# A change to a kernel

A Trainium2 kernel in raw Bass. Each change is traced through the code before it is run; then its result is given, and at the end why.

## The inputs

From the reference program:

~~~python
kernel_name = 'mk_vit_tower_cls_d4_tok_img1024_r4_820176'
~~~

The reference program's inputs, by name, type and shape:

~~~text
x: float32 [32, 3, 128, 128]
cls_tok: float32 [1, 1, 256]
L0_tok_W: float32 [256, 768]
L0_tok_b: float32 [256]
L0_attn_w_qkv: float32 [3072, 256]
L0_attn_w_proj: float32 [256, 1024]
L0_attn_b_proj: float32 [256]
L0_ffn_w1: float32 [256, 1024]
L0_ffn_b1: float32 [1024]
L0_ffn_w2: float32 [1024, 256]
L0_ffn_b2: float32 [256]
L1_attn_ln_gamma: float32 [256]
L1_attn_ln_beta: float32 [256]
L1_attn_w_qkv: float32 [3072, 256]
L1_attn_w_out: float32 [256, 1024]
L1_attn_b_out: float32 [256]
L1_ffn_Wg: float32 [256, 8]
L1_ffn_W1: float32 [8, 256, 512]
L1_ffn_W2: float32 [8, 256, 512]
L1_ffn_W3: float32 [8, 512, 256]
L2_attn_w_disp: float32 [256, 256]
L2_attn_b_disp: float32 [256]
L2_attn_w_val: float32 [256, 256]
L2_attn_b_val: float32 [256]
L2_attn_rel_pos_emb: float32 [32, 16]
L2_attn_w_state: float32 [16, 16]
L2_attn_b_state: float32 [16]
L2_attn_w_strain: float32 [16, 16]
L2_attn_b_strain: float32 [16]
L2_attn_w_state_i: float32 [16, 16]
L2_attn_w_state_j: float32 [16, 16]
L2_attn_w_pos: float32 [16, 16]
L2_attn_w_bond_out: float32 [16, 1]
L2_attn_b_bond_out: float32 [1]
L2_attn_w_damage: float32 [16, 16]
L2_attn_b_damage: float32 [16]
L2_attn_w_damage_out: float32 [16, 1]
L2_attn_b_damage_out: float32 [1]
L2_attn_w_cproj: float32 [256, 256]
L2_attn_b_cproj: float32 [256]
L2_ffn_wg: float32 [256, 16]
L2_ffn_bg: float32 [16]
L2_ffn_w1: float32 [16, 256, 64]
L2_ffn_b1: float32 [16, 64]
L2_ffn_w2: float32 [16, 64, 256]
L2_ffn_b2: float32 [16, 256]
L2_ffn_gamma: float32 [256]
L2_ffn_beta: float32 [256]
L3_attn_W_attn: float32 [256, 768]
L3_attn_b_attn: float32 [768]
L3_attn_W_proj: float32 [256, 256]
L3_attn_b_proj: float32 [256]
L3_ffn_Wg: float32 [256, 8]
L3_ffn_bg: float32 [8]
L3_ffn_W1: float32 [8, 256, 256]
L3_ffn_b1: float32 [8, 256]
L3_ffn_W2: float32 [8, 256, 256]
L3_ffn_b2: float32 [8, 256]
~~~

## The kernel

This version passes the check below. Parts that the changes do not touch are left out, as marked.

~~~python
import concourse.bass as bass
from concourse import mybir
from contextlib import ExitStack
f32 = mybir.dt.float32
bf16 = mybir.dt.bfloat16
i32 = mybir.dt.int32
ACT = mybir.ActivationFunctionType
ALU = mybir.AluOpType
AX = mybir.AxisListType
B, NPATCH, S, D = 32, 64, 65, 256
T = B * S
KC = D // 128
GS = 4
GT = GS * S
NG = B // GS
FT = 416
NF = T // FT
HEADS = 16
DH = 64
INNER = HEADS * DH
# ... lines 21 to 41 left out
def layernorm(nc, k, src, dst, affine=None, loads=None, twice=False, onto=None):
# ... lines 43 to 45 left out
    def spread(t):
        at = 4 + 2 * (t % 2)
        return k.PS[:, at:at + 2, 0:2 * Q]
# ... lines 49 to 52 left out
    with ExitStack() as st:
# ... lines 54 to 100 left out
        def _(act):
            def shift(t):
                act.wait_ge(k.normed, t + 1)
                for c in range(KC):
                    nc.scalar.activation(dst[:, c, cols[t]], dst[:, c, cols[t]], ACT.Identity, scale=affine[:, c:c + 1],
                                         bias=affine[:, KC + c:KC + c + 1]).then_inc(k.shifted, 1)
# ... lines 107 to 135 left out
        def _(dve):
            def pair(t):
                nc.vector.tensor_tensor(XA[:, t], src[:, 0, cols[t]], src[:, 1, cols[t]], ALU.add).then_inc(k.paired, 1)
            pair(0)
            pair(1)
            for t in range(NF + 1):
                if t + 2 < NF:
                    pair(t + 2)
# ... lines 144 to 164 left out
            if onto is not None:
                for t in range(NF):
                    if t < ON_POOL:
                        dve.wait_ge(k.shifted, KC * (t + 1))
# ... lines 169 to 172 left out
def tokens(nc, k):
    with ExitStack() as st:
# ... lines 175 to 201 left out
            nc.gpsimd.memset(k.EPS[:, 1:2], 0.25).then_inc(k.consts, 1)
            nc.gpsimd.memset(k.EPS[:, 2:3], -MAGIC).then_inc(k.consts, 1)
            nc.gpsimd.memset(k.EPS[:, 3:4], -HALF).then_inc(k.consts, 1)
            nc.gpsimd.memset(k.EPS[:, 4:5], -QK8 * HALF).then_inc(k.consts, 1)
            nc.gpsimd.memset(k.EPS[:, 5:6], -SMAGIC).then_inc(k.consts, 1)
            nc.gpsimd.memset(k.EPS[:, 6:7], 0.25 - SMAGIC).then_inc(k.consts, 1)
            nc.gpsimd.memset(k.EPS[:, 7:8], LN_EPS * LN_EPS).then_inc(k.consts, 1)
            nc.gpsimd.memset(k.ZEROS[:, :], 0.0).then_inc(k.consts, 1)
        @block.tensor
        def _(pe):
            for g in range(NG):
                pe.wait_ge(k.patch[g], 16)
                for m in range(KC):
                    if g == 0:
                        pe.wait_ge(k.tok_w[m], 16)
                    n = g * KC + m
                    if n >= 4:
                        pe.wait_ge(k.evicted, n - 3)
                    for j in range(6):
                        mm = nc.tensor.matmul(k.ps[n % 4][:, 0:G], WT[:, j, m * 128:(m + 1) * 128],
                                              P[:, j, g * G:(g + 1) * G], start=(j == 0), stop=(j == 5))
                    mm.then_inc(k.filled, 1)
        @block.scalar
        def _(act):
            act.wait_ge(k.tok_b, 32)
            for g in range(NG):
                for m in range(KC):
                    n = g * KC + m
                    act.wait_ge(k.filled, n + 1)
                    nc.scalar.activation(Hs[:, m, g * GS:(g + 1) * GS, 1:S],
                                         k.ps[n % 4][:, 0:G].rearrange("p (b s) -> p b s", s=NPATCH),
                                         ACT.Identity, bias=k.TOKB[:, m:m + 1]).then_inc(k.evicted, 1)
        @block.vector
        def _(dve):
            nc.vector.memset(k.PICK[:, :, :], 0.0).then_inc(k.copied, 1)
            dve.wait_ge(k.copied, 1)
            for b in range(4):
                nc.vector.memset(k.PICK[32 * b:32 * b + 1, b % 2, :], 1.0).then_inc(k.copied, 1)
            dve.wait_ge(k.tok_b, 32)
            for m in range(KC):
                nc.vector.tensor_copy(Hs[:, m, :, 0], k.CLS[:, m:m + 1].to_broadcast([128, B])).then_inc(k.centred, 1)
    nc.all_engine_barrier(sems_to_clear=k.step_sems)
PHASE_TILES = 12
PHASES = 2 * NG
UNITS = PHASES * GS
def phase_tile(n):
    p, i = n // PHASE_TILES, n % PHASE_TILES
    if i < 8:
        return p, i % 2, i // 2
    return p, 2, i - 8
def qkv_feature_tile(nc, k, bank, n):
    p, kind, j = phase_tile(n)
    g, h = p // 2, p % 2
    at = kind * INNER + h * 512 + j * 128
    for c in range(KC):
        mm = nc.tensor.matmul(bank[:, 0:GT], k.WQKV[:, c, at:at + 128], k.XN[:, c, g * GT:(g + 1) * GT],
                              start=(c == 0), stop=(c == KC - 1))
    return mm
def attention_fixed_point(nc, k):
# ... lines 261 to 267 stand in the diff
        def sb(name, shape, dt=f32):
            return st.enter_context(nc.sbuf_tensor(name, shape, dt))
        QK = sb("a0_qk", [128, 2, 4, 2, GT])
        VT = sb("a0_v_features", [128, 2, 4, GT])
        V = sb("a0_v", [S, GS, 512])
        C = sb("a0_moved", [128, 3, 2, GT])
        SG = sb("a0_sign", [128, 2, 2, GT], bf16)
        VN = sb("a0_v_negative", [128, 2, GT])
        P = sb("a0_probs", [S, 4, W])
        SN = sb("a0_score_negative", [S, 2, W])
        SUM = sb("a0_sum", [S, 2, 8])
        PT = sb("a0_probs_t", [S, 2, W])
        CO = sb("a0_out_moved", [128, 2, GT])
        SO = sb("a0_out_sign", [128, 2, GT], bf16)
        OT = sb("a0_out", [128, 2, 8, GT])
        Z = sb("a0_proj", [128, 2, GT])
        ZN = sb("a0_proj_negative", [128, 2, GT])
        ZB = sb("a0_proj_bias", [128, 2, KC])
        lin = [k.PS[:, 0:2], k.PS[:, 2:4]]
        ST, PV, misc = k.PS[:, 4:6], k.ps[6], k.ps[7]
        minus_magic, minus_half, minus_half8 = k.EPS[:, 2:3], k.EPS[:, 3:4], k.EPS[:, 4:5]
# ... lines 289 to 294 stand in the diff
            return n // PAIRS * 2 + max(n % PAIRS - 4, 0)
        def queries_before(n):
            return n // PAIRS * 4 + min(n % PAIRS, 4)
        def projection_of(v):
            g, m = (v - 14) // 8, (v - 14) % 8
            return (g, m) if 0 <= g < NG and m < KC else None
        def unit(v):
            return 0 <= v < UNITS
        def by_row(ap):
            return ap.rearrange("p (r c) -> p r c", r=2)
        def by_head(ap):
            return ap.rearrange("p (a c) -> p a c", c=S)
# ... lines 307 to 324 stand in the diff
                    pe.wait_ge(k.rounded, 4 * (p + 1))
                if v >= 4:
                    pe.wait_ge(k.copied, v - 3)
                elif v >= 1:
                    pe.wait_ge(k.score_signed, v)
                for j in range(4):
                    for r in range(2):
                        rows = slice(r * 64, r * 64 + 64)
                        mm = nc.tensor.matmul(ST[0:S, r, j * S:(j + 1) * S], QK[rows, p % 2, j, 0, s * S:(s + 1) * S],
                                              QK[rows, p % 2, j, 1, s * S:(s + 1) * S], start=True, stop=True)
                mm.then_inc(k.scored, 1)
            def turn_probs(v):
                pe.wait_ge(k.probs, v + 1)
                pe.wait_ge(k.score_signed, min(v + 4, UNITS))
                if v >= UNITS - 3:
                    pe.wait_ge(k.copied, v)
                for r in range(2):
                    for j in range(4):
                        a = r * GT + j * S
                        mm = nc.tensor.transpose(ST[0:S, r, j * S:(j + 1) * S], P[:, v % 4, a:a + S], k.IDENT[0:S, 0:S])
                mm.then_inc(k.transposed, 1)
            def turn_values(v, projections):
                p, s = v // GS, v % GS
                if s == 0:
                    pe.wait_ge(k.v_rounded, 2 * (p + 1))
                if v >= 1:
                    pe.wait_ge(k.values, v)
                if projections:
                    pe.wait_ge(k.biased, projections)
                for j in range(4):
                    mm = nc.tensor.transpose(misc[0:S, j * 128:(j + 1) * 128], VT[:, p % 2, j, s * S:(s + 1) * S], k.IDENT[:, :])
                mm.then_inc(k.turned, 1)
            def weigh(v):
                s = v % GS
                pe.wait_ge(k.copied, v + 1)
                pe.wait_ge(k.values, v + 1)
                if v >= 1:
                    pe.wait_ge(k.out_moved, v)
                for j in range(4):
                    for r in range(2):
                        a, b = j * 128 + r * 64, r * GT + j * S
                        mm = nc.tensor.matmul(PV[r * 64:r * 64 + 64, j * S:(j + 1) * S], V[:, s, a:a + 64],
                                              PT[:, v % 2, b:b + S], start=True, stop=True)
                mm.then_inc(k.weighted, 1)
            def project(g, m, turned):
                pe.wait_ge(k.out_done, 8 * (g + 1))
                pe.wait_ge(k.values, turned)
                if g + m:
                    pe.wait_ge(k.biased, KC * g + m)
                for j in range(8):
                    mm = nc.tensor.matmul(misc[:, 0:GT], k.WPROJ[:, j, m * 128:(m + 1) * 128], OT[:, g % 2, j, :],
                                          start=(j == 0), stop=(j == 7))
                mm.then_inc(k.projected, 1)
# ... lines 378 to 388 stand in the diff
                    turn_values(v - 2, projections)
# ... lines 390 to 397 stand in the diff
        @block.scalar
        def _(act):
            def split(n):
                act.wait_ge(k.filled, n + 1)
                if is_value(n):
                    p, i = n // PAIRS, n % PAIRS - 4
                    if n >= 3:
                        act.wait_ge(k.rounded, queries_before(n - 2))
                        act.wait_ge(k.v_rounded, values_before(n - 2))
                    nc.scalar.activation(C[:, n % 3], lin[n % 2][:, :, 0:GT], ACT.Relu, bias=minus_half).then_inc(k.relued, 1)
                    if values_before(n):
                        act.wait_ge(k.moved, n if i else n - 4)
                    nc.scalar.activation(VN[:, :, :], lin[n % 2][:, :, 0:GT], ACT.Relu, bias=minus_half,
                                         scale=-1.0).then_inc(k.v_split, 1)
                else:
                    if queries_before(n) >= 2:
                        act.wait_ge(k.moved, n - 1)
                    nc.scalar.activation(SG[:, queries_before(n) % 2], lin[n % 2][:, :, 0:GT], ACT.Sign).then_inc(k.signed, 1)
            for v in SLOTS:
                todo = pairs_of(v)
                if unit(v - 5):
                    u = v - 5
                    act.wait_ge(k.weighted, u + 1)
                    if u >= 2:
                        act.wait_ge(k.out_moved, u - 1)
                    nc.scalar.activation(SO[:, u % 2], PV[:, 0:GT], ACT.Sign).then_inc(k.out_signed, 1)
                if unit(v):
                    act.wait_ge(k.scored, v + 1)
                    if v >= 4:
                        act.wait_ge(k.transposed, v - 3)
                    nc.scalar.activation(by_row(P[:, v % 4]), ST[0:S, :, 0:GT], ACT.Relu,
                                         bias=minus_half8[0:S]).then_inc(k.relued, 1)
                    if v >= 2:
                        act.wait_ge(k.score_moved, v - 1)
                    nc.scalar.activation(by_row(SN[:, v % 2]), ST[0:S, :, 0:GT], ACT.Relu, bias=minus_half8[0:S],
                                         scale=-1.0).then_inc(k.score_signed, 1)
                for n in todo[:1]:
                    split(n)
                if unit(v - 1):
                    u = v - 1
                    act.wait_ge(k.score_done, u + 1)
                    nc.scalar.activation(P[:, u % 4], P[:, u % 4], ACT.Exp, bias=minus_magic[0:S],
                                         scale=1.0 / QK8).then_inc(k.exped, 1)
                if unit(v - 2):
                    u = v - 2
                    act.wait_ge(k.turned, u + 1)
                    if u >= GS:
                        act.wait_ge(k.weighted, u - GS + 1)
                    nc.scalar.activation(V[:, u % GS, :], misc[0:S, :], ACT.Identity, bias=minus_magic[0:S]).then_inc(k.values, 1)
                if unit(v - 3):
                    u = v - 3
                    act.wait_ge(k.transposed, u + 1)
                    if u >= 2:
                        act.wait_ge(k.weighted, u - 1)
                    nc.scalar.activation(by_row(PT[:, u % 2]), ST[0:S, :, 0:GT], ACT.Identity,
                                         bias=minus_magic[0:S]).then_inc(k.copied, 1)
                for n in todo[1:]:
                    split(n)
# ... lines 456 to 467 left out
        def _(pool):
            def high(dst, ap):
                return nc.gpsimd.tensor_scalar(dst, ap, MAGIC - CLIP, -MAGIC, ALU.max, ALU.add)
            for v in SLOTS:
                todo = pairs_of(v)
# ... lines 473 to 485 left out
                for n in todo:
                    if is_value(n):
                        continue
                    p, i = n // PAIRS, n % PAIRS
# ... lines 490 to 494 left out
        def _(dve):
            def move(n):
# ... lines 497 to 500 left out
                else:
# ... lines 502 to 505 left out
                    nc.vector.scalar_tensor_tensor(C[:, n % 3], SG[:, queries_before(n) % 2], -HALF, lin[n % 2][:, :, 0:GT],
                                                   ALU.mult, ALU.add).then_inc(k.moved, 1)
            def low(n):
                dve.wait_ge(k.moved, n + 1)
                if is_value(n):
                    p, i = n // PAIRS, n % PAIRS - 4
# ... lines 512 to 516 left out
                    nc.vector.tensor_scalar(C[:, n % 3], C[:, n % 3], MAGIC, MAGIC + CLIP, ALU.add, ALU.min).then_inc(k.clipped, 1)
            nc.vector.tensor_scalar(ZB[:, 0], k.A0B[:, :], -HALF, None, ALU.add).then_inc(k.offset, 1)
            nc.vector.tensor_scalar(ZB[:, 1], k.A0B[:, :], -1.0, -HALF, ALU.mult, ALU.add).then_inc(k.offset, 1)
            for v in SLOTS:
                todo = pairs_of(v)
                o = v - 5
                if unit(o):
                    dve.wait_ge(k.out_signed, o + 1)
                    if o >= 2:
                        dve.wait_ge(k.out_done, o - 1)
                    nc.vector.scalar_tensor_tensor(CO[:, o % 2], SO[:, o % 2], -HALF, PV[:, 0:GT], ALU.mult,
                                                   ALU.add).then_inc(k.out_moved, 1)
                if unit(v):
                    dve.wait_ge(k.score_signed, v + 1)
                    nc.vector.scalar_tensor_tensor(P[:, v % 4], P[:, v % 4], QK8 * CLIP, SN[:, v % 2], ALU.min,
                                                   ALU.subtract).then_inc(k.score_moved, 1)
                if unit(o):
                    dve.wait_ge(k.out_moved, o + 1)
                    nc.vector.tensor_scalar(CO[:, o % 2], CO[:, o % 2], MAGIC, MAGIC + CLIP, ALU.add, ALU.min).then_inc(k.out_clipped, 1)
                for n in todo[:1]:
                    move(n)
                if unit(v):
                    dve.wait_ge(k.score_moved, v + 1)
                    nc.vector.tensor_scalar(P[:, v % 4], P[:, v % 4], -QK8 * CLIP, QK8 * MAGIC, ALU.max,
                                            ALU.add).then_inc(k.score_done, 1)
                for n in todo[:1]:
                    low(n)
                if unit(v - 2):
                    u = v - 2
                    dve.wait_ge(k.multiplied, u + 1)
                    nc.vector.tensor_scalar(P[:, u % 4], P[:, u % 4], -HALF, MAGIC, ALU.add, ALU.add).then_inc(k.probs, 1)
                if unit(v - 1):
                    u = v - 1
                    dve.wait_ge(k.exped, u + 1)
                    if u >= 2:
                        dve.wait_ge(k.multiplied, u - 1)
                    nc.vector.reduce_sum(SUM[:, u % 2], by_head(P[:, u % 4]), AX.X).then_inc(k.rowsum, 1)
                for n in todo[1:]:
                    move(n)
                if unit(v - 1):
                    u = v - 1
                    dve.wait_ge(k.rowsum, u + 1)
                    nc.vector.reciprocal(SUM[:, u % 2], SUM[:, u % 2]).then_inc(k.inverted, 1)
                for n in todo[1:]:
                    low(n)
                if projection_of(v - 1):
                    g, m = projection_of(v - 1)
                    i = KC * g + m
                    h = k.H[:, m, g * GT:(g + 1) * GT]
                    dve.wait_ge(k.biased, i + 1)
                    nc.vector.scalar_tensor_tensor(Z[:, i % 2], Z[:, i % 2], CLIP, ZN[:, i % 2], ALU.min,
                                                   ALU.subtract).then_inc(k.proj_moved, 1)
                    dve.wait_ge(k.proj_moved, i + 1)
                    nc.vector.tensor_scalar(Z[:, i % 2], Z[:, i % 2], -CLIP, MAGIC, ALU.max, ALU.add).then_inc(k.proj_clipped, 1)
                    dve.wait_ge(k.proj_clipped, i + 1)
                    nc.vector.scalar_tensor_tensor(h, Z[:, i % 2], -MAGIC, h, ALU.add, ALU.add).then_inc(k.added, 1)
    nc.all_engine_barrier(sems_to_clear=k.step_sems)
def ffn_piecewise(nc, k, stores):
# ... lines 575 to 581 stand in the diff
        def sb(name, shape):
            return st.enter_context(nc.sbuf_tensor(name, shape, f32))
        X = sb("f0_moved", [128, 2, 2, FT])
        XQ = sb("f0_rounded", [128, 2, 2 * FT])
        FL = sb("f0_floor", [128, 2, 2 * FT])
        LEFT = sb("f0_minus_rest", [128, 2, 2 * FT])
        Y0 = sb("f0_y0", [128, 2, 2 * FT])
        Y1 = sb("f0_y1", [128, 2, 2 * FT])
        DY = sb("f0_dy", [128, 2, 2 * FT])
        HID = sb("f0_hidden", [128, 2 * PP, 2, FT])
        OQ = sb("f0_out", [128, KC, FT])
        block = st.enter_context(nc.Block())
        W1, W2 = k.F0W1, k.F0W2
        @block.sync
        def _(sp):
            stores(sp)
        @block.tensor
        def _(pe):
            pe.wait_ge(wsem, wcount)
            for n in range(N + LAG):
                if n < N:
                    t, i = n // PP, n % PP
                    if n >= 2:
                        pe.wait_ge(k.evicted, n - 1)
                    for r in range(2):
                        m = 2 * i + r
                        for c in range(KC):
                            mm = nc.tensor.matmul(k.ps[2 * (n % 2) + r][:, 0:FT], W1[:, c, m * 128:(m + 1) * 128],
                                                  k.XN[:, c, t * FT:(t + 1) * FT], start=(c == 0), stop=(c == KC - 1))
                    mm.then_inc(k.filled, 1)
                if n >= LAG:
                    j = n - LAG
                    t, i = j // PP, j % PP
                    pe.wait_ge(k.rounded, j + 1)
                    if i == 0 and t >= 2:
                        pe.wait_ge(k.shifted, t - 1)
                    for r in range(2):
                        q = 2 * i + r
                        for m in range(KC):
                            mm = nc.tensor.matmul(k.ps[4 + 2 * (t % 2) + m][:, 0:FT], W2[:, q, m * 128:(m + 1) * 128],
                                                  HID[:, j % (2 * PP), r, :], start=(q == 0), stop=(q == NH - 1))
                    if i == PP - 1:
                        mm.then_inc(k.projected, 1)
        @block.scalar
        def _(act):
            def evict(n):
                act.wait_ge(k.filled, n + 1)
                if n >= 2:
                    act.wait_ge(k.quantised, n - 1)
                for r in range(2):
                    m = 2 * (n % PP) + r
                    done = nc.scalar.activation(X[:, n % 2, r], k.ps[2 * (n % 2) + r][:, 0:FT], ACT.Identity, bias=k.F0B[:, m:m + 1])
                done.then_inc(k.evicted, 1)
            evict(0)
            for n in range(N):
                if n + 1 < N:
                    evict(n + 1)
                act.wait_ge(k.floored, n + 1)
                if n >= 2:
                    act.wait_ge(k.added, n - 1)
                nc.scalar.activation(Y0[:, n % 2], FL[:, n % 2], ACT.Gelu, bias=minus_smagic).then_inc(k.gelu0, 1)
                nc.scalar.activation(Y1[:, n % 2], FL[:, n % 2], ACT.Gelu, bias=next_smagic).then_inc(k.gelu1, 1)
        @block.vector
        def _(dve):
            def segment(n):
                dve.wait_ge(k.evicted, n + 1)
                nc.vector.tensor_scalar(XQ[:, n % 2], flat(X[:, n % 2]), FMAGIC, -FMAGIC, ALU.add, ALU.add).then_inc(k.quantised, 1)
                dve.wait_ge(k.quantised, n + 1)
                if n >= 2:
                    dve.wait_ge(k.gelu1, n - 1)
                nc.vector.tensor_scalar(FL[:, n % 2], XQ[:, n % 2], -SFLOOR, SMAGIC, ALU.add, ALU.add).then_inc(k.floored, 1)
                dve.wait_ge(k.floored, n + 1)
                nc.vector.scalar_tensor_tensor(LEFT[:, n % 2], FL[:, n % 2], -SMAGIC, XQ[:, n % 2], ALU.add,
                                               ALU.subtract).then_inc(k.offset, 1)
            def interpolate(n):
                dve.wait_ge(k.gelu0, n + 1)
                dve.wait_ge(k.gelu1, n + 1)
                nc.vector.tensor_tensor(DY[:, n % 2], Y1[:, n % 2], Y0[:, n % 2], ALU.subtract).then_inc(k.subtracted, 1)
                dve.wait_ge(k.offset, n + 1)
                dve.wait_ge(k.subtracted, n + 1)
                nc.vector.scalar_tensor_tensor(DY[:, n % 2], LEFT[:, n % 2], -4.0, DY[:, n % 2], ALU.mult,
                                               ALU.mult).then_inc(k.multiplied, 1)
                dve.wait_ge(k.multiplied, n + 1)
                nc.vector.tensor_tensor(DY[:, n % 2], DY[:, n % 2], Y0[:, n % 2], ALU.add).then_inc(k.added, 1)
                dve.wait_ge(k.added, n + 1)
                if n >= 2 * PP:
                    dve.wait_ge(k.projected, n // PP - 1)
                nc.vector.tensor_scalar(flat(HID[:, n % (2 * PP)]), DY[:, n % 2], FMAGIC, -FMAGIC, ALU.add,
                                        ALU.add).then_inc(k.rounded, 1)
# ... lines 671 to 676 stand in the diff
                done.then_inc(k.centred, 1)
                dve.wait_ge(k.centred, t + 1)
                nc.vector.scalar_tensor_tensor(h, OQ[:, :, :], -FMAGIC, h, ALU.add, ALU.add).then_inc(k.shifted, 1)
            for n in range(N + 1):
                if n < N:
# ... lines 682 to 689 stand in the diff
    W = 2 * GT
    LIN = PHASES * PHASE_TILES
    SLOTS = range(-GS, UNITS + 6)
    wsem, wcount = k.attn_loaded[1]
    with ExitStack() as st:
        def sb(name, shape, dt=f32):
            return st.enter_context(nc.sbuf_tensor(name, shape, dt))
        QK = sb("a1_qk", [128, 2, 2, 4, GT])
        VT = sb("a1_v_features", [128, 2, 4, GT])
        V = sb("a1_v", [S, GS, 512])
        SM = sb("a1_probs", [S, 3, W])
        PT = sb("a1_probs_t", [S, 2, W])
        MX = sb("a1_max", [S, 2, 8])
        SUM = sb("a1_sum", [S, 2, 8])
        OT = sb("a1_out", [128, 2, 8, GT])
        lin, PV, misc = k.ps[0:2], k.ps[2], k.ps[3]
        Sc, Tr = k.PS[:, 4:6], k.PS[:, 6:8]
        def tiles_of(v):
            return [n for n in range(3 * (v + GS), 3 * (v + GS) + 3) if n < LIN]
        def projection_of(v):
            g, m = (v - 10) // 8, (v - 10) % 8
            return (g, m) if 0 <= g < NG and m < KC else None
        def by_row(ap):
            return ap.rearrange("p (r c) -> p r c", r=2)
        def by_head(ap):
            return ap.rearrange("p (a c) -> p a c", c=S)
        block = st.enter_context(nc.Block())
        @block.tensor
        def _(pe):
            def tile(n):
                if n >= 2:
                    pe.wait_ge(k.evicted, n - 1)
                qkv_feature_tile(nc, k, lin[n % 2], n).then_inc(k.filled, 1)
            def scores(v):
                p, s = v // GS, v % GS
                if s == 0:
                    pe.wait_ge(k.evicted, PHASE_TILES * p + 8)
                if v >= 1:
                    pe.wait_ge(k.masked, v)
                for j in range(4):
                    for r in range(2):
                        rows = slice(r * 64, r * 64 + 64)
                        mm = nc.tensor.matmul(Sc[0:S, r, j * S:(j + 1) * S], QK[rows, p % 2, 0, j, s * S:(s + 1) * S],
                                              QK[rows, p % 2, 1, j, s * S:(s + 1) * S], start=True, stop=True)
                mm.then_inc(k.scored, 1)
            def turn_probs(v):
                pe.wait_ge(k.probs, v + 1)
                if v >= 1:
                    pe.wait_ge(k.copied, v)
                for r in range(2):
                    for j in range(4):
                        a = r * GT + j * S
                        mm = nc.tensor.transpose(Tr[0:S, r, j * S:(j + 1) * S], SM[:, v % 3, a:a + S], k.IDENT[0:S, 0:S])
                mm.then_inc(k.transposed, 1)
            def turn_values(v, projections):
                p, s = v // GS, v % GS
                if s == 0:
                    pe.wait_ge(k.evicted, PHASE_TILES * (p + 1))
# ... lines 748 to 777 left out
            for v in SLOTS:
                todo = tiles_of(v)
                if 0 <= v < UNITS:
                    scores(v)
                for n in todo[:1]:
# ... lines 783 to 785 left out
                for n in todo[1:2]:
# ... lines 787 to 790 left out
                for n in todo[2:]:
# ... lines 792 to 798 left out
        def _(act):
            def evict(n):
                p, kind, j = phase_tile(n)
                act.wait_ge(k.filled, n + 1)
# ... lines 803 to 806 left out
                dst = QK[:, p % 2, kind, j, :] if kind < 2 else VT[:, p % 2, j, :]
                nc.scalar.activation(dst, lin[n % 2][:, 0:GT], ACT.Copy).then_inc(k.evicted, 1)
            for v in SLOTS:
                todo = tiles_of(v)
# ... lines 811 to 822 left out
                for n in todo[:1]:
# ... lines 824 to 830 left out
                for n in todo[1:2]:
# ... lines 832 to 838 left out
                for n in todo[2:]:
# ... lines 840 to 871 left out
def gated_slots(nc, k, E, WG, bias, store):
# ... lines 873 to 878 left out
    LAG = 3
    TURN_AT = 11
    with ExitStack() as st:
# ... lines 882 to 909 left out
        def _(pe):
            def first(n):
# ... lines 912 to 914 left out
                for c in range(KC):
                    mm = nc.tensor.matmul(inner[n % 3][:, 0:FT], k.F2W1[:, c, m * 128:(m + 1) * 128], k.XN[:, c, cols[t]],
# ... lines 917 to 941 left out
            for h in range(2):
                for c in range(KC):
                    for q in range(4):
                        at = (B // 4 * q + GS * h) * S
                        mm = nc.tensor.matmul(k.ps[2 + h][32 * q:32 * q + 32, 0:GT], WG[:, c, :], k.XN[:, c, at:at + GT],
                                              start=(c == 0), stop=(c == KC - 1))
                mm.then_inc(k.filled, 1)
# ... lines 949 to 964 left out
            for n in range(N + LAG):
                if n < N:
                    select(n)
                if n >= LAG:
                    second(n - LAG)
        @block.scalar
        def _(act):
# ... lines 972 to 974 left out
            for h in range(2):
                act.wait_ge(k.filled, h + 1)
# ... lines 977 to 988 left out
        def _(dve):
# ... lines 990 to 1028 left out
            def output(t):
                dve.wait_ge(k.projected, t + 1)
                for m in range(KC):
                    x = k.XN[:, m, cols[t]]
                    nc.vector.tensor_tensor(x, x, outs[2 * (t % 2) + m][:, 0:FT], ALU.add).then_inc(k.added, 1)
# ... lines 1034 to 1061 left out
            for n in range(N):
# ... lines 1063 to 1067 left out
                if n >= NH and n % NH == LAG:
                    output(t - 1)
            output(NF - 1)
# ... lines 1071 to 1082 left out
CH = 128
# ... lines 1084 to 1087 left out
def experts_sorted(nc, k, kind, K, WG, bias, weights, WIDTH, NF1, TILE, out=None):
    PAIR = kind == "swiglu"
# ... lines 1090 to 1095 left out
    with ExitStack() as st:
# ... lines 1097 to 1143 left out
        def _(pe):
            pe.wait_ge(k.gate_w, 16 * k.gate_loads)
            for x in range(KC):
                for q in range(4):
                    mm = nc.tensor.matmul(k.ps[6][32 * q:32 * q + 32, 0:512], WG[:, x, :], k.XN[:, x, 512 * q:512 * q + 512],
                                          start=(x == 0), stop=(x == KC - 1))
            mm.then_inc(k.filled, 1)
            at, n = tokens_of[-1]
            for x in range(KC):
                nc.tensor.matmul(k.ps[1][0:n, 0:NE], k.XN[:, x, at:at + n], WG[:, x, 0:NE],
                                 start=(x == 0), stop=(x == KC - 1))
            for c, (at, n) in enumerate(tokens_of):
                if c == 4:
# ... lines 1157 to 1159 left out
                    mm.then_inc(k.filled, 1)
                if c >= 4:
                    pe.wait_ge(k.evicted, c - 3)
                for x in range(KC):
                    mm = nc.tensor.transpose(k.ps[2 + c % 4][0:n, x * 128:(x + 1) * 128], k.XN[:, x, at:at + n], k.IDENT[:, :])
# ... lines 1165 to 1224 left out
            for c, (at, n) in enumerate(tokens_of):
# ... lines 1226 to 1233 left out
        def _(act):
# ... lines 1235 to 1238 left out
            act.wait_ge(k.filled, 1)
# ... lines 1240 to 1271 left out
            for c, (at, n) in enumerate(tokens_of):
# ... lines 1273 to 1278 left out
        def _(dve):
# ... lines 1280 to 1298 left out
            dve.wait_ge(k.filled, 2)
# ... lines 1300 to 1420 left out
            for c, (at, n) in enumerate(tokens_of):
# ... lines 1422 to 1424 left out
                h = k.H[:, :, at:at + n]
# ... lines 1426 to 1450 left out
        def _(sp):
            for chunks in groups:
                sp.wait_ge(k.evicted, chunks[-1] + 1)
                at, n = tokens_of[chunks[0]]
                many = len(chunks)
                sp.dma_start(k.ROWS[at:at + many * n, :].rearrange("(c p) d -> p c d", p=n),
# ... lines 1457 to 1468 left out
            for g, chunks in enumerate(groups):
                at, n = tokens_of[chunks[0]]
                many = len(chunks)
                for i in range(K):
                    sp.dma_start(G[0:n, chunks[0]:chunks[0] + many, i, :],
                                 k.MADE[i * NCH * CH + at:i * NCH * CH + at + many * n, :].rearrange("(c p) d -> p c d", p=n)).then_inc(k.returned[g], 16)
            if out is not None:
                for chunks in groups:
                    sp.wait_ge(k.added, chunks[-1] + 1)
                    at, end = chunks[0] * CH, min((chunks[-1] + 1) * CH, T)
                    sp.dma_start(out[:, :, at:end].rearrange("x p t -> p x t"), k.H[:, :, at:end]).then_inc(k.stored, 16)
                sp.wait_ge(k.stored, k.stores + 16 * len(groups))
    nc.all_engine_barrier(sems_to_clear=k.step_sems)
def windows(nc, k, skewed):
# ... lines 1483 to 1485 left out
    QUADS = LAGS // 4
    LAG = [16 * half + 4 * q + i for half in range(2) for i in range(4) for q in range(4)]
    PREP = 7
    ON_POOL, AFTER = [18, 19, 22, 23, 31], [13, 14, 17, 18, 27]
    with ExitStack() as st:
# ... lines 1491 to 1520 left out
        def _(pe):
            def disp(x):
                if x >= 2:
                    pe.wait_ge(k.signed, 2 * x - 2)
                for m in range(KC):
                    for c in range(KC):
                        mm = nc.tensor.matmul(k.ps[6 + m][:, 0:GT], P["disp"][:, c, m * 128:(m + 1) * 128],
                                              k.XN[:, c, x * GT:(x + 1) * GT], start=(c == 0), stop=(c == KC - 1))
                mm.then_inc(k.filled, 1)
            def turn(x):
# ... lines 1531 to 1535 left out
                mm.then_inc(k.filled, 1)
            def average(x):
# ... lines 1538 to 1543 left out
                mm.then_inc(k.filled, 1)
            def state(x):
# ... lines 1546 to 1548 left out
                mm.then_inc(k.filled, 1)
            def strain(x, i):
# ... lines 1551 to 1555 left out
                mm.then_inc(k.filled, 1)
            def damage(x):
# ... lines 1558 to 1560 left out
                mm.then_inc(k.filled, 1)
            def opened(half):
                for m in range(KC):
                    nc.tensor.matmul(cols(k.ps[4 * half + m]), k.IDENT[:, :], MASK[:, half].unsqueeze(1).to_broadcast([128, GS, S]),
                                     start=True, stop=False)
                for m in range(KC):
                    nc.tensor.matmul(k.ps[4 * half + 2 + m][:, 0:GT], k.ZEROB[:, 0:128], k.ZEROB[:, 0:GT], start=True, stop=False)
            def closed(half):
                for bank in range(4 * half, 4 * half + 4):
                    mm = nc.tensor.matmul(k.ps[bank][:, 0:GT], k.ZEROB[:, 0:128], k.ZEROB[:, 0:GT], start=False, stop=True)
                return mm
            def quad(g, j):
                half, i = j // 4, j % 4
                at = (3 - i) * 8
                pe.wait_ge(k.gelu0, LAGS * g + 4 * j + 4)
                for m in range(KC):
                    for kind in range(2):
                        for q in range(4):
                            lag, slot = LAG[4 * j + q], (LAGS * g + 4 * j + q) % SLOTS
                            rows32 = slice(32 * (3 - q), 32 * (4 - q))
                            mm = nc.tensor.matmul(cols(k.ps[4 * half + 2 * kind + m])[rows32, :, lag:S],
                                                  k.LOGW[:, kind, 24 - at:56 - at], rows(U[:, slot, kind], m)[:, :, 0:S - lag],
                                                  start=False, stop=False)
                if i == 3:
                    mm = closed(half)
                mm.then_inc(k.bonded, 1)
            def to_positions(g, s):
                pe.wait_ge(k.combined, 2 * g + 2)
                if s >= 2:
                    pe.wait_ge(k.shifted, GS * g + s - 1)
                for m in range(KC):
                    for half in range(2):
                        o = m * 256 + (1 - half) * 128
                        mm = nc.tensor.transpose(k.ps[4 + s % 2][0:S, o:o + 128], LG[:, half, m, s * S:(s + 1) * S], k.IDENT[:, :])
# ... lines 1595 to 1603 left out
            for g in range(NG):
# ... lines 1605 to 1633 left out
                if g:
                    pe.wait_ge(k.shifted, GS * g)
# ... lines 1636 to 1641 left out
        def _(act):
            def evict(x, i):
                act.wait_ge(k.filled, done(x, i))
# ... lines 1645 to 1661 left out
            def damages(g, half):
                act.wait_ge(k.bonded, QUADS * g + 4 * half + 4)
                if g or half:
                    act.wait_ge(k.combined, 2 * g + half)
                nc.scalar.activation(SIG[:, :, :], banks(4 * half + 2), ACT.Tanh, scale=0.5, bias=HB[:, 0:1]).then_inc(k.signed, 1)
            def exponential(g):
                act.wait_ge(k.shifted, GS * (g + 1))
# ... lines 1669 to 1672 left out
            for g in range(NG):
                x = g + 1
                after = {6: [0], 8: [1], 10: [2], 12: [3], 14: [4], 16: [5], 18: [6]} if x < NG else {}
                for n in range(LAGS):
                    inner = U[:, (LAGS * g + n) % SLOTS].rearrange("p a r s -> p (a r) s")[:, :, 0:S - LAG[n]]
# ... lines 1678 to 1694 left out
        def _(pool):
            for g in range(NG):
                for n, behind in zip(ON_POOL, AFTER):
                    w = S - LAG[n]
# ... lines 1699 to 1701 left out
                    nc.gpsimd.tensor_tensor(U[:, (LAGS * g + n) % SLOTS, 1, :, 0:w], ADs[:, g % 2, :, 0:w],
                                            BDs[:, g % 2, :, LAG[n]:S], ALU.add).then_inc(k.subtracted, 1)
        @block.vector
        def _(dve):
            def combine(g, half):
                i = 2 * g + half
                lg = LG[:, half]
                dve.wait_ge(k.signed, i + 1)
                if half == 0 and g:
                    dve.wait_ge(k.transposed, GS * g)
                nc.vector.scalar_tensor_tensor(lg, SIG[:, :, :], -5.0, banks(4 * half), ALU.mult, ALU.add).then_inc(k.combined, 1)
            def centre(g, s):
# ... lines 1714 to 1721 left out
                nc.vector.tensor_tensor(WS[:, s], got,
                                        top.unsqueeze(2).to_broadcast([S, KC, LAGS, 8]), ALU.subtract).then_inc(k.shifted, 1)
# ... lines 1724 to 1740 left out
            for g in range(NG):
                dve.wait_ge(k.evicted, done(g, 5))
                for n, lag in enumerate(LAG):
                    w = S - lag
                    at = QUADS * g + n // 4
                    slot = (LAGS * g + n) % SLOTS
                    if at >= 3:
                        dve.wait_ge(k.bonded, at - 2)
# ... lines 1749 to 1781 left out
        mm = nc.tensor.matmul(out[r:r + 32, :], V32[:, s, 8 * c + h, :], PT[:, h * S:(h + 1) * S],
                              start=(h % 2 == 0), stop=(h % 2 == 1))
    return mm
def windows_out(nc, k, skewed):
# ... lines 1786 to 1788 left out
    with ExitStack() as st:
# ... lines 1790 to 1816 left out
        def _(pe):
            def values(b):
                if b >= 1:
                    pe.wait_ge(k.values, b)
                for c in range(KC):
                    mm = nc.tensor.matmul(val[0:S, 0:D], k.XN[:, c, b * S:(b + 1) * S], k.A2W["val"][:, c, :],
                                          start=(c == 0), stop=(c == KC - 1))
                mm.then_inc(k.filled, 1)
# ... lines 1825 to 1880 left out
        def _(dve):
# ... lines 1882 to 1893 left out
            for v in SLOTS:
                b = v // 2 + 1
                if v % 2 == 0 and b < B:
                    dve.wait_ge(k.filled, b + 1)
# ... lines 1898 to 1911 left out
def small_tables(nc, k):
    with nc.Block() as block:
        @block.tensor
        def _(pe):
            pe.wait_ge(k.a2_w, 16 * k.a2_loads)
            nc.tensor.matmul(k.ps[0][:, 0:LAGS], k.WPOS[:, :], k.REL[:, :], start=True, stop=True).then_inc(k.filled, 1)
        @block.scalar
        def _(act):
            act.wait_ge(k.a2_w, 16 * k.a2_loads)
            act.wait_ge(k.filled, 1)
# ... lines 1922 to 1930 left out
def attention_narrow(nc, k):
    W = 2 * GT
    SLOTS = range(-GS, UNITS + 13)
    with ExitStack() as st:
# ... lines 1935 to 1945 left out
        PV, lin = k.ps[6], k.ps[7]
# ... lines 1947 to 1950 left out
        def products_of(v):
            p, s = v // GS + 1, v % GS
            if s != 2:
                return [("qk v"[s], p)] if p < PHASES else []
# ... lines 1955 to 1965 left out
        def _(pe):
            def product(n):
                kind, what = products[n]
# ... lines 1969 to 1972 left out
                if kind in "qk":
                    g, c = what // 2, what % 2
                    t = 2 * "qk".index(kind) + c
                    for j in range(KC):
                        mm = nc.tensor.matmul(lin[:, 0:GT], k.A3W[:, j, t * 128:(t + 1) * 128], k.XN[:, j, g * GT:(g + 1) * GT],
                                              start=(j == 0), stop=(j == KC - 1))
                elif kind == "v":
                    g, c = what // 2, what % 2
                    for s in range(GS):
                        at = g * GT + s * S
                        for j in range(KC):
                            mm = nc.tensor.matmul(lin[0:S, s * 128:(s + 1) * 128], k.XN[:, j, at:at + S],
                                                  k.A3W[:, j, 2 * D + c * 128:2 * D + (c + 1) * 128],
                                                  start=(j == 0), stop=(j == KC - 1))
                else:
                    g, m = what
                    pe.wait_ge(k.out_moved, 8 * (g + 1))
                    for c in range(KC):
                        mm = nc.tensor.matmul(lin[:, 0:GT], k.A3P[:, c, m * 128:(m + 1) * 128], OT[:, g % 2, c, :],
                                              start=(c == 0), stop=(c == KC - 1))
                mm.then_inc(k.filled, 1)
# ... lines 1994 to 2039 left out
        def _(act):
            n = 0
            for v in SLOTS:
# ... lines 2043 to 2053 left out
                for kind, what in products_of(v):
                    n += 1
                    if kind in "qk":
                        i, c = "qk".index(kind), what % 2
                        act.wait_ge(k.filled, n)
                        if what >= 2:
                            act.wait_ge((k.scored, k.spread)[i], GS * (what - 1))
                        nc.scalar.activation(QK[:, what % 2, i, :], lin[:, 0:GT], ACT.Identity,
# ... lines 2062 to 2088 left out
        def _(dve):
# ... lines 2090 to 2093 left out
            for v in SLOTS:
# ... lines 2095 to 2118 left out
                for kind, what in products_of(v):
                    n += 1
                    if kind == "v":
                        c = what % 2
                        dve.wait_ge(k.filled, n)
                        if what >= 2:
                            dve.wait_ge(k.weighted, GS * (what - 1))
                        got = lin[0:S, 0:512].rearrange("p (s a e w) -> p s a e w", s=GS, e=2, w=DH3)
# ... lines 2127 to 2131 left out
                    if kind == "o":
                        g, m = what
                        h = k.H[:, m, g * GT:(g + 1) * GT]
                        dve.wait_ge(k.filled, n)
                        nc.vector.scalar_tensor_tensor(h, lin[:, 0:GT], k.A3B[:, 4 + m:5 + m], h, ALU.add, ALU.add).then_inc(k.added, 1)
    nc.all_engine_barrier(sems_to_clear=k.step_sems)
STEP_SEMS = ("filled evicted summed centred squared varied rooted inverted normed shifted xg "
# ... lines 2139 to 2146 left out
def tower(nc, d, out):
    ctx = ExitStack()
    with ctx:
# ... lines 2150 to 2158 left out
        k.XN = sb("normed_x", [128, KC, T])
        k.WA = sb("weights_a", [128, 8192])
        k.WB = sb("weights_b", [128, 6144])
        k.WQKV = k.WA[:, 0:6144].rearrange("p (k n) -> p k n", k=KC)
# ... lines 2163 to 2215 left out
        k.PS = ctx.enter_context(nc.psum_tensor("banks", [128, 8, 512], f32))
        k.ps = [k.PS[:, i] for i in range(8)]
        (k.filled, k.evicted, k.summed, k.centred, k.squared, k.varied, k.rooted, k.inverted,
         k.normed, k.shifted, k.xg, k.moved, k.rounded, k.scored, k.exped, k.probs, k.out_moved, k.weighted,
# ... lines 2220 to 2248 left out
        gate2 = nc.dram_tensor("gates_2", (B, 16, S), f32, kind="Internal").ap()
        k.ROWS = nc.dram_tensor("normed_rows", (T, D), f32, kind="Internal").ap()
        k.MADE = nc.dram_tensor("expert_rows", (2 * NCH * CH + sorted_tiles(2, 256) * 256, D), f32, kind="Internal").ap()
        skewed = nc.dram_tensor("skewed_weights", (B, S * (S + LAGS) * HEADS), f32, kind="Internal").ap()
# ... lines 2253 to 2269 left out
        def load_attn(sp, i):
            sp.dma_start(k.WQKV, d[f"attn{i}_wqkv"].rearrange("k p n -> p k n")).then_inc(k.attn_w, 16)
# ... lines 2272 to 2277 left out
        layernorm(nc, k, k.H, k.XN, loads=load_tables)
        attention_fixed_point(nc, k)
        layernorm(nc, k, k.H, k.XN, loads=load_attn1)
        ffn_piecewise(nc, k, zero_stores)
        layernorm(nc, k, k.H, k.XN, k.A1LN, twice=True)
        attention_softmax(nc, k)
        layernorm(nc, k, k.H, k.XN, loads=load_late)
        experts_sorted(nc, k, "swiglu", 2, k.WG1, None, d["experts1"], 3072, 4, 128)
        small_tables(nc, k)
        layernorm(nc, k, k.H, k.XN)
        windows(nc, k, skewed)
        windows_out(nc, k, skewed)
        layernorm(nc, k, k.H, k.XN)
        gated_slots(nc, k, 16, k.WG2, k.BG2[:, :], gate2)
        layernorm(nc, k, k.XN, k.XN, k.F2LN, onto=k.H)
        layernorm(nc, k, k.H, k.XN)
        attention_narrow(nc, k)
        layernorm(nc, k, k.H, k.XN)
# ... lines 2296 to 2336 left out
    before = (np.arange(NE)[None, :] < np.arange(NE)[:, None]).astype(f).reshape(-1)
# ... lines 2338 to 2382 left out
def kernel(**inputs):
# ... lines 2384 to 2388 left out
    d = {n[3:]: nc.dram_tensor(n, v.shape, mybir.dt.from_np(v.dtype), kind="ExternalInput").ap()
         for n, v in arrays.items()}
    out = nc.dram_tensor("out_h", (KC, 128, T), f32, kind="ExternalOutput").ap()
# ... lines 2392 to 2395 left out
~~~

## The check

Each version is built for the chip and then run in the instruction-level simulator with its race detector on. The run must end, and the outputs must be finite and agree with the reference within bounds. A version can fail by a data race, a semaphore race, a deadlock, NaN or inf, wrong values, a read of memory that it has not written, or a refusal by the build. The simulator fills memory that was never written with NaN and refuses most reads of bytes that still belong to an earlier tile.

## Change 1, to the kernel above

~~~diff
--- before.py
+++ after.py
@@ -261,7 +261,7 @@
     W = 2 * GT
     PAIRS = 6
     NP = PHASES * PAIRS
-    FIRST = (0, 2, 3, 5, 6)
+    FIRST = (0, 1, 3, 4, 6)
     SLOTS = range(-GS, UNITS + 11)
     wsem, wcount = k.attn_loaded[0]
     with ExitStack() as st:
@@ -289,6 +289,9 @@
         def pairs_of(v):
             p, s = v // GS + 1, v % GS
             return [PAIRS * p + i for i in range(FIRST[s], FIRST[s + 1])] if p < PHASES else []
+        def halves_of(v):
+            p, s = v // GS + 1, v % GS
+            return [divmod(2 * PAIRS * p + i, 2) for i in range(3 * s, 3 * s + 3)] if p < PHASES else []
         def is_value(n):
             return n % PAIRS >= 4
         def values_before(n):
@@ -307,18 +310,18 @@
         block = st.enter_context(nc.Block())
         @block.tensor
         def _(pe):
-            def pair(n):
+            def half(n, r):
                 p, i = n // PAIRS, n % PAIRS
                 g, h = p // 2, p % 2
-                if n >= 2:
+                if n >= 2 and r == 0:
                     pe.wait_ge(k.moved, n - 1)
-                for r in range(2):
-                    kind, j = (2, 2 * (i - 4) + r) if i >= 4 else (r, i)
-                    at = kind * INNER + h * 512 + j * 128
-                    for c in range(KC):
-                        mm = nc.tensor.matmul(lin[n % 2][:, r, 0:GT], k.WQKV[:, c, at:at + 128], k.XN[:, c, g * GT:(g + 1) * GT],
-                                              start=(c == 0), stop=(c == KC - 1))
-                mm.then_inc(k.filled, 1)
+                kind, j = (2, 2 * (i - 4) + r) if i >= 4 else (r, i)
+                at = kind * INNER + h * 512 + j * 128
+                for c in range(KC):
+                    mm = nc.tensor.matmul(lin[n % 2][:, r, 0:GT], k.WQKV[:, c, at:at + 128], k.XN[:, c, g * GT:(g + 1) * GT],
+                                          start=(c == 0), stop=(c == KC - 1))
+                if r == 1:
+                    mm.then_inc(k.filled, 1)
             def scores(v):
                 p, s = v // GS, v % GS
                 if s == 0:
@@ -378,11 +381,11 @@
             pe.wait_ge(wsem, wcount)
             turned = projections = 0
             for v in SLOTS:
-                todo = pairs_of(v)
+                todo = halves_of(v)
                 if unit(v):
                     scores(v)
-                for n in todo[:1]:
-                    pair(n)
+                for n, r in todo[:2]:
+                    half(n, r)
                 if unit(v - 4):
                     weigh(v - 4)
                 if unit(v - 2):
@@ -390,8 +393,8 @@
                     turned += 1
                 if unit(v - 3):
                     turn_probs(v - 3)
-                for n in todo[1:]:
-                    pair(n)
+                for n, r in todo[2:]:
+                    half(n, r)
                 if projection_of(v):
                     project(*projection_of(v), turned)
                     projections += 1
@@ -575,7 +578,7 @@
     NH = 8
     PP = NH // 2
     N = PP * NF
-    LAG = 2
+    LAG = 3
     wsem, wcount = k.ffn0_loaded
     minus_smagic, next_smagic = k.EPS[:, 5:6], k.EPS[:, 6:7]
     with ExitStack() as st:
@@ -671,6 +674,8 @@
             def output(t):
                 h = k.H[:, :, t * FT:(t + 1) * FT]
                 dve.wait_ge(k.projected, t + 1)
+                if t >= 1:
+                    dve.wait_ge(k.shifted, t)
                 for m in range(KC):
                     done = nc.vector.tensor_scalar(OQ[:, m, :], k.ps[4 + 2 * (t % 2) + m][:, 0:FT], k.F0B[:, NH + m:NH + m + 1],
                                                    FMAGIC, ALU.add, ALU.add)
@@ -682,8 +687,8 @@
                     segment(n)
                 if n >= 1:
                     interpolate(n - 1)
-                if n > PP and n % PP == LAG + 1:
-                    output(n // PP - 1)
+                if n >= 2 * PP and n % PP == 0:
+                    output(n // PP - 2)
             output(NF - 1)
     nc.all_engine_barrier(sems_to_clear=k.step_sems)
 def attention_softmax(nc, k):
~~~

### Trace

**Step 1. Hunks.**
- FIRST: (0,2,3,5,6) becomes (0,1,3,4,6). It changes which pairs ScalarE, VectorE and GpSimd handle in each slot.
- New `halves_of(v)`: three (pair, half) items per slot, for the PE only.
- `pair(n)` becomes `half(n, r)`. It touches `lin` (banks 0-3), waits on `moved` only at r == 0 and increments `filled` only at r == 1.
- PE loop: `todo[:2]` runs before `weigh`, `todo[2:]` after `turn_probs`.
- FFN: LAG 2 becomes 3 (HID, banks 4-7, `rounded`, `projected`).
- `output(t)` gains a wait on `shifted` >= t (OQ).
- `output` is called at n >= 8 with n % 4 == 0, as `output(n // 4 - 2)`.

**Step 2. Are the PE's and the other engines' lists the same pairs in the same order?** For phase p, with pairs counted from 6p, the PE does:
- s=0: (0,0),(0,1) early, (1,0) late.
- s=1: (1,1),(2,0) early, (2,1) late.
- s=2: (3,0),(3,1) early, (4,0) late.
- s=3: (4,1),(5,0) early, (5,1) late.

FIRST gives the others [0], [1,2], [3], [4,5]. `divmod(12p+i, 2)` covers 12 halves per phase, each once and in order. `filled` therefore rises by one per pair, and `filled >= n+1` means both halves of pair n. The r=0 half carries no increment, but the PE's matmuls complete in program order, so the increment on the later r=1 half covers it.

**Step 3. Does the r=1 half need a wait of its own?** `lin[n % 2]` is a two-bank pair. The r=0 wait `moved >= n-1` means that move(n-2) is complete. For a query pair, move's STT reads `lin[...][:, :, 0:GT]`, both banks at once, after Sign. For a value pair, ScalarE's two Relus read both banks. The wait at the head of the value branch of `move` is in left-out lines that the diff does not alter. So by r=0 both banks are free to the same degree as before. Nothing but pair n writes them until (n,1), and half (1,0) left waiting over a slot boundary sits in bank 2 while pair 0 is read from banks 0 and 1. There is no bank overlap. `start=(c==0)` acts in its own bank, and each half is a closed group.

**Step 4. Can the PE's wait on `moved` form a cycle?**
- (6p+1,0), late in s0, needs move(6p-1): VectorE, s3 of the previous slot, late.
- (6p+2,0), early in s1, needs move(6p): s0, early.
- (6p+3,0), early in s2, needs move(6p+1): s1, early.
- (6p+4,0), late in s2, needs move(6p+2): s1, late.
- (6p+5,0), early in s3, needs move(6p+3): s2.
- (6p+6,0), early in the next s0, needs move(6p+4): s3, early.

All lie in the previous slot. VectorE's and ScalarE's work of slot v-1 needs from the PE scores(v-1), weigh(v-6), turn_values(v-3), turn_probs(v-4), the projection of slot v-1 and the fills of slot v-1, all issued before slot v. The first slots, v=-4, do pairs 0 and 1 with n < 2 and no wait. The last phase's halves stop at slot 27 through `p < PHASES`.

**Step 5. Do ScalarE's early and late splits find their fills in the slot?** Early `split` takes pair 0, 1, 3 or 4. Their r=1 halves are all in `todo[:2]`, before weigh. Late `split` takes pair 2 or 5, whose r=1 half is `todo[2]`. ScalarE reaches the late split after waiting on `transposed` and `turned`, which the PE issues before the late half. The PE's turn_probs(v-3) waits on `score_signed >= v+1`, which ScalarE gives before any split of slot v. No cycle.

**Step 6. Values 4 and 5 now share a slot. Does `VN` deadlock?** split(5) waits on `moved >= 5`, that is move(4). VectorE runs it as `todo[:1]` in the same slot, behind out_signed and score_signed, both given early by ScalarE, and split(4) is early too. Order: split(4), move(4), split(5), move(5). For the next phase, split(10) waits on `moved >= 6`, earlier by a phase. `SG`: split(2) waits on `moved >= 1`; split(1) precedes it in s1. split(6) waits on `moved >= 5`, given in s3 early. Nothing hangs.

**Step 7. Three C slots.** split(4) waits on `rounded >= 4p+2` (pair 1, s1) and split(5) on `rounded >= 4p+3` (pair 2, s1), with v_rounded of earlier phases. Pair n-3 is counted by `queries_before(n-2)` and `values_before(n-2)` regardless of slot. The waits in `move` for queries and in GpSimd's rounding are left out; the printed ones are keyed by n, not by slot. A late query moves from s0 to s1, where no `projection_of` work falls (v % 8 is 6 or 7, and VectorE's part 7 or 0), so GpSimd sees less in that slot.

**Step 8. Consumers of QK and VT.** Query pair 3 stays in s2 and scores(4p) waits on `rounded >= 4(p+1)`. Value pair 4 moves later, from s2 to s3; turn_values(4p) runs in slot 4p+2 and waits on `v_rounded >= 2(p+1)`. Overwriting VT[p%2] later than before, after turn_values of phase p-2 (slots 4p-6 to 4p-3), only gains distance.

**Step 9. FFN, PE and VectorE by hand.** N=20, PE to n=22. The PE at n waits on `rounded >= n-2`, given in VectorE iteration n-2, which needs fills up to n-2. ScalarE's evict(n+1) needs fill n+1, which follows PE iteration n. That closes without a cycle. Outputs: n=8 -> 0, 12 -> 1, 16 -> 2, 20 -> 3, then output(4); each of the five once.
- output(0) needs projected 1: j=3, PE n=6, rounded 4. Done by then.
- PE j=8 (n=11) needs shifted 1: output(0) at VectorE n=8, before rounded 9 of n=9.
- j=12 (n=15) needs shifted 2: output(1) at n=12; it needs projected 2, j=7, rounded 8.
- j=16 (n=19) needs shifted 3: output(2) at n=16, projected 3 from j=11.
- output(3) at n=20 needs j=15; output(4) needs j=19, PE n=22, rounded 20.

**Step 10. HID and banks.** HID has 8 slots. interpolate(8) waits on projected 1 (j=0..3 read), interpolate(12) on projected 2, interpolate(16) on projected 3 from PE n=14, which needs only rounded 12 and shifted 1. A lag of 3 never passes this guard. Banks 4,5 (even t) and 6,7 (odd t): the PE re-enters a pair only with `shifted >= t-1`, that is output(t-2) complete, and that output reads exactly that pair.

**Step 11. OQ when output(3) and output(4) are adjacent.** The h update reads OQ, and the next output overwrites it. Before, other waited work lay between. Now `shifted >= 4` stands before output(4)'s writes. For t=1..3 the value t has been reached by output(t-1), earlier in VectorE's own stream, so the wait cannot hang. `shifted` has one incrementer in this block. The later read of OQ waits on centred t+1.

**Step 12. Weighing.** No new operand shapes or allocations appear. The riskiest access is half (n,1) written a slot after its only wait; it is closed by `if n >= 2 and r == 0: pe.wait_ge(k.moved, n - 1)`, since moved covers both banks. In the FFN the adjacent outputs are closed by `dve.wait_ge(k.shifted, t)`. Remaining doubt lies in the left-out waits of `move`, `low` and GpSimd. The forecast is a pass.

Verdict before the run: it passes the check (chance of passing: 91 in 100).

### Result

The version passed the check. It also gave the right result on a Trainium2 chip.

## Why change 1 passed

A near version failed with a data race:

~~~text
RaceCondition: Single-core race (core 0)
WRITE(f0_out) without proper synchronization with prior op READ(f0_out) which is DVE instruction #883, but this WRITE is only synchronized with DVE instructions through #882.
Prior Instruction I-7967 : DVE TensorScalarPtr wait:S[centred]>=4 out=[dt.float32@residual_set+1248:[[4160, 128], [2080, 2], [1, 416]]] in=[dt.float32@f0_out_set:[[832, 128], [1, 832]], -49152, dt.float32@residual_set+1248:[[4160, 128], [2080, 2], [1, 416]]] op0=AluOpType.add reverse0=False op1=AluOpType.add reverse1=False apply_transpose=False is_tensor_scalar_addr=False is_scalar_tensor_tensor=True is_tensor_tensor_scan=False negate_second_output=False  update:S[shifted]++1
[cut]
~~~

From that version to this one:

~~~diff
--- before.py
+++ after.py
@@ -675,4 +675,6 @@
                 h = k.H[:, :, t * FT:(t + 1) * FT]
                 dve.wait_ge(k.projected, t + 1)
+                if t >= 1:
+                    dve.wait_ge(k.shifted, t)
                 for m in range(KC):
                     done = nc.vector.tensor_scalar(OQ[:, m, :], k.ps[4 + 2 * (t % 2) + m][:, 0:FT], k.F0B[:, NH + m:NH + m + 1],
~~~

The change splits the linear pairs across slots. It also moves `output(t)` to `n % PP == 0`, and that second part is where it could most easily break. At n=20 the loop runs `output(3)`, and `output(NF - 1)` follows directly. VectorE then overwrites `OQ`, which the last instruction of `output(3)` reads. The old wait, `dve.wait_ge(k.projected, t + 1)` with t=4, does not cover that read: projected 5 needs rounded 20 from `interpolate(19)`, which stands before `output(3)`.

The line that keeps it right is `if t >= 1: dve.wait_ge(k.shifted, t)`. For t=4 it waits for the increment of that very reader.

The near version lacks only this wait, and the message fits. The prior reader is #883, `wait:S[centred]>=4`, with residual offset 1248 = 3 x 416, so `output(3)`. The unordered WRITE to `f0_out` is therefore `output(4)`'s, known complete only through #882.

The rule comes from the message: on VectorE a same-engine overwrite needs a wait or an explicit drain that covers the earlier read. The Trainium skill's Vector engine page measures only the read-after-write case.

In the original kernel `output(3)` ran at n=19, and `interpolate(19)` with its waits stood before `output(4)`. The near version on a chip is not run.

The trace in hindsight. Step 11 decided it: it found the adjacent `output(3)` and `output(4)` and the `shifted >= 4` wait between them.

Step 4 is false in "stop at slot 27": UNITS is 64 and PHASES is 16, so `p < PHASES` ends the halves after slot 59.

Step 7 is false in "GpSimd sees less in that slot": s1 held one query pair (2) and now holds two (1 and 2). Neither changes the outcome.

Steps 3 and 7 leaned on left-out lines of `move` and the GpSimd rounding. The simulator pass and the right chip result settle those doubts for this version as run.

To carry over. When a change moves a call that reuses a single buffer, check the last trips, where two calls may become adjacent on one engine, and look for a wait there that covers the previous call's last reader.
